# A change to a kernel

A Trainium2 kernel in raw Bass. Each change is traced through the code before it is run; then its result is given, and at the end why.

## The inputs

From the reference program:

~~~python
kernel_name = 'mk_conv_preact_d4_conv_nchw64_r2_c9aec5'
~~~

The reference program's inputs, by name, type and shape:

~~~text
x: float32 [4, 32, 96, 96]
L0_conv_w_qkv: float32 [96, 32]
L0_conv_rel_h: float32 [1, 14, 1, 4]
L0_conv_rel_w: float32 [1, 1, 14, 4]
L1_conv_W_ih: float32 [512, 32]
L1_conv_W_hh: float32 [512, 128]
L1_conv_b_ih: float32 [512]
L1_conv_b_hh: float32 [512]
L1_conv_W_lin: float32 [32, 128]
L1_conv_b_lin: float32 [32]
L2_conv_p_w: float32 [18, 32, 3, 3]
L2_conv_p_b: float32 [18]
L2_conv_m_w: float32 [9, 32, 3, 3]
L2_conv_m_b: float32 [9]
L2_conv_conv_w: float32 [32, 32, 3, 3]
L3_conv_M: float32 [8, 8]
~~~

## The kernel

This version passes the check below. Parts that the changes do not touch are left out, as marked.

~~~python
import itertools
from contextlib import ExitStack
import concourse.bass as bass
from concourse import mybir
F32 = mybir.dt.float32
BF16 = mybir.dt.bfloat16
I32 = mybir.dt.int32
U32 = mybir.dt.uint32
ALU = mybir.AluOpType
ACT = mybir.ActivationFunctionType
AX = mybir.AxisListType
P = 128
B, C, H, W = 4, 32, 96, 96
J = 4
R = H // J
HALO = 3
XR = R + 2 * HALO
GN_EPS = 1e-5
BLOCK = 8
WIN = BLOCK + 2 * HALO
HEADS = 4
D = C // HEADS
# ... lines 23 to 28 stand in the diff
ROWS = NTERM * 2 * D
NT = R // BLOCK
NG = 2 * NT
NU = NG * J
KR = 4
SLOTS = 3
PSLOTS = 4
K_TERMS = (slice(0, 3), slice(3, 5), slice(5, 6))
STORES = 6
HID = 128
CHUNKS = ((0, 8), (8, 24), (24, 48), (48, 96))
CHUNK = max(b - a for a, b in CHUNKS)
LIN = 8
GATE_I = 512 - 2 * W
JOINT = (False, True)
HIST = 16
NTAP = 9
PADW = W + 2
NOFF = 2 * NTAP
NOUT = NOFF + NTAP
BLK = 32
NCOL = W // BLK
TROWS = R + 2
TABLE = TROWS * PADW * J
MROWS = 8
CH = MROWS * NCOL
NCH = R // MROWS
UNITS = R * NCOL
GUNITS = NCOL
NGRP = UNITS // GUNITS
GN = GUNITS * BLK
ADDS = 2
NADD = NGRP // ADDS
SLOTS2 = 4
RING = 6
TURNS = [(r, r + 1) for r in range(1, R + 2, 2)] + [(0,)]
HIGH_ORDER = [i + 1 - 2 * (i % 2) for i in range(len(TURNS) - 2)] + [len(TURNS) - 2]
HIGH_AT = {i: n + 1 for n, i in enumerate(HIGH_ORDER)}
TSTORES = ((1, 9, 4, 6), (9, 17, 8, 10), (17, 24, 12, 12), (24, 26, 13, 13), (0, 1, 14, 13))
BS = 8
PAIR = 2 * BS
# ... lines 70 to 76 stand in the diff
    kind, i = USES[b][s]
    of = {"q": G + 2, "k": G + 2, "v": G + 1, "o": G - 1}[kind]
    return (kind, of, i) if 0 <= of < NG else None
def last_use(G, b, s):
    if s:
        return use_at(G, b, s - 1)
    return use_at(G, b - 1, 2) if b else None
# ... lines 84 to 97 stand in the diff
MISC = misc_order()
NM = len(MISC)
MISC_NUMBER = {use: n for n, use in enumerate(MISC)}
def due_units():
    stages = ((2 * (6 + 3 * NU) + W + PREP_POINTS, 0),
              (6 + 3 * NU, 47), (PREP_POINTS, 55),
              (6 + 3 * NU, 101), (W, 130), (PREP_POINTS, 138),
# ... lines 105 to 113 left out
def convolution_points(due):
    convolve_at, add_at = [], []
    for k in range(B * NGRP):
        at = first_point(due, GUNITS * (k + 1)) + 2
        if k % ADDS == 0 and k:
            at = max(at, add_at[-1] + 1)
        convolve_at.append(at)
        if k % ADDS == ADDS - 1:
            add_at.append(at + 2)
# ... lines 123 to 132 left out
def network(nc, x_in, l0, l1, l2, l3, out):
# ... lines 134 to 137 left out
    tables = [nc.dram_tensor(f"sample_table{p}", [TABLE, 4 * C], F32, kind="Internal").ap() for p in range(B)]
    k_parts = nc.dram_tensor("k_parts", [2, P, NTERM, NB * KEYS], BF16, kind="Internal").ap()
    q_parts = nc.dram_tensor("q_parts", [2, P, NTERM, NB * 2 * QS], BF16, kind="Internal").ap()
    x_parts = nc.dram_tensor("x_parts", [2, P, 3, W, R], BF16, kind="Internal").ap()
    ctx = ExitStack()
    with ctx:
        def sb(name, shape, dt=F32, where=ctx):
            return where.enter_context(nc.sbuf_tensor(name, shape, dt))
        def sem(name):
            return ctx.enter_context(nc.semaphore(name))
        x = sb("x", [P, B, XR, W])
        ident = sb("ident", [P, P])
        quart = sb("quart", [P, P])
        wq = sb("wq", [P, P])
        wk = sb("wk", [P, P])
        wv = sb("wv", [P, P])
        relb = sb("relb", [P, KEYS])
# ... lines 155 to 185 left out
        with ExitStack() as a0:
            strip = sb("strip", [P, 2, WIN, SCOLS], where=a0)
            xwin = sb("xwin", [P, NB, KEYS], where=a0)
            k32 = sb("k32", [P, NB, KEYS], where=a0)
            kp = sb("kp", [P, 3, NB, KEYS], BF16, where=a0)
            q32 = sb("q32", [P, NB, 2, QS], where=a0)
            qp = sb("qp", [P, 3, NB, 2, QS], BF16, where=a0)
            kst = sb("kst", [P, KR, 2, NB, KEYS], BF16, where=a0)
            qst = sb("qst", [P, KR, 2, NB, 2, QS], BF16, where=a0)
            v = sb("v", [HKEYS, 2, NB * 2, J, HEADS, D + 1], where=a0)
            pt = sb("pt", [HKEYS, PSLOTS, 2, 2, 2 * QS], where=a0)
            mx = sb("mx", [P, 2, 2, NB], where=a0)
            mparts = sb("mparts", [2 * NB, 2, 2, P], BF16, where=a0)
            osb = sb("osb", [P, J, BLOCK * NB * BLOCK], where=a0)
            sums_in = sb("sums_in", [P, 2, 2, BLOCK * NB * BLOCK // 2], where=a0)
        with ExitStack() as a1:
            xs = sb("xs", [P, 2, J, W, R], BF16, where=a1)
            xn = sb("xn", [P, 2, CHUNK, R], where=a1)
            part = sb("part", [P, 2, 3, CHUNK, R], BF16, where=a1)
# ... lines 205 to 231 left out
        bank0 = ctx.enter_context(nc.psum_tensor("bank0", [P, 512], F32))
        gates_all = ctx.enter_context(nc.psum_tensor("gates", [P, 2048], F32))
        gates = [gates_all[:, 1024 * i:1024 * (i + 1)] for i in range(2)]
        last = [ctx.enter_context(nc.psum_tensor(f"bank{i}", [P, 512], F32)) for i in range(5, 8)]
        bank = [bank0[:, :]] + [gates[i][:, 512 * h:512 * (h + 1)] for i in range(2) for h in range(2)] + [b[:, :] for b in last]
        out_ps = [bank[0][:, ADDS * GN * i:ADDS * GN * (i + 1)] for i in range(2)]
        mean_ps = bank[0][:, 2 * ADDS * GN:2 * ADDS * GN + 1]
        var_ps = bank[0][:, 2 * ADDS * GN + 1:2 * ADDS * GN + 2]
# ... lines 240 to 245 stand in the diff
        turn_ps = bank[1:5]
        off_ps = bank[5:7]
        t_ps = bank[1:3]
        o_ps = bank[3:5]
        x_loaded = [[sem(f"x_loaded{p}{i}") for i in range(3)] for p in range(B)]
        consts_in = sem("consts_in")
        later_in = sem("later_in")
# ... lines 253 to 271 left out
        win_ready = sem("win_ready")
        misc_done = sem("misc_done")
        k32_ready = sem("k32_ready")
        k_cast = sem("k_cast")
        k_rest = sem("k_rest")
        k_split = sem("k_split")
        q32_ready = sem("q32_ready")
        q_cast = sem("q_cast")
        q_rest = sem("q_rest")
        q_split = sem("q_split")
        v_ready = sem("v_ready")
        parts_stored = [sem(f"parts_stored{i}") for i in range(2)]
# ... lines 284 to 289 stand in the diff
        exp_done = sem("exp_done")
        pv_done = sem("pv_done")
        pv_read = sem("pv_read")
        sums_in_done = sem("sums_in_done")
        recip_done = sem("recip_done")
        quot_done = sem("quot_done")
        x_added = sem("x_added")
# ... lines 297 to 339 left out
        row_multiplied = sem("row_multiplied")
        row_added = sem("row_added")
        out_stored = sem("out_stored")
        MATH = 21
        FIRST_CONSTS = 7
        LATER_CONSTS = 7
        TEMPS = 6
# ... lines 347 to 352 stand in the diff
        @block.sync
        def _(sp):
            def load_x(p):
                for i in range(3):
                    rows = slice((0, 11, 19)[i], (11, 19, XR)[i])
                    sp.dma_start(x[:, p, rows, :], x_in[p, :, rows, :]).then_inc(x_loaded[p][i], 16)
            def store_k(p, G, i):
                GG = NG * p + G
                sp.wait_ge(*((k_cast, 2 * GG + i + 1) if i < 2 else (k_split, GG + 1)))
                terms = K_TERMS[i]
                sp.dma_start(k_parts[G % 2, :, terms, :],
                             kp[:, i].rearrange("p b n -> p (b n)").unsqueeze(1).to_broadcast(
                                 [P, terms.stop - terms.start, NB * KEYS])).then_inc(parts_stored[G % 2], 16)
# ... lines 366 to 370 left out
            def stacks_free(p, G):
                for j in range(KR):
                    wait(sp, stacked[j], 32 * (NG * p + G - 1))
            def load_stack(p, U):
                G, j = U // J, U % J
                sp.wait_ge(parts_stored[G % 2], 16 * STORES * (NG // 2 * p + G // 2 + 1))
                wait(sp, st_done, NB * (NU * p + U - KR + 1))
                for stack, parts in ((kst[0:ROWS, j].rearrange("p a k n -> p a (k n)"), k_parts),
                                     (qst[0:ROWS, j].rearrange("p a k s q -> p a (k s q)"), q_parts)):
                    sp.dma_start(stack, parts[G % 2, C * j:C * (j + 1)].rearrange("(g r) t n -> (r t) g n", r=2 * D)).then_inc(
                        stacked[j], 16)
            def place_maxima(p, U):
                sp.wait_ge(m_split, 2 * (NU * p + U + 1))
                for i in range(2):
                    sp.dma_start(qst[ROWS + i:ROWS + i + 1, U % KR], mparts[0:2 * NB, U % 2, i, :]).then_inc(m_placed[U % KR], 16)
            def attention(p):
                wait(sp, tab_stored, 16 * len(TSTORES) * TABLES_BEFORE[p])
# ... lines 388 to 399 left out
                for U in range(NU):
# ... lines 401 to 463 left out
        def _(pool):
# ... lines 465 to 480 left out
            then(pool.tensor_tensor(bias_a[0:96], bias_a[0:96], bias_b[0:96], ALU.add))
# ... lines 482 to 490 left out
            for p in range(B):
                pool.wait_ge(tab_stored, 16 * len(TSTORES) * (p + 1))
                for u in range(UNITS):
# ... lines 494 to 497 left out
                    wait(pool, reduced, uu - RING + 1)
                    pool.sem_inc(pool_passed, 1)
                    for n in range(NTAP):
                        at = index[:, chunk % SLOTS2, u % CH, n:n + 1].bitcast(U32)
                        pool.indirect_dma_start(
                            out=got[:, uu % RING, n, :], out_offset=None, in_=tables[p],
                            in_offset=bass.IndirectOffsetOnAxis(ap=at, axis=0)).then_inc(gathered[uu % RING], 16)
        @block.scalar
        def _(act):
            gn_count = 0
            for dst, src in ((quart[:, :], quarter), (wk[:, :], w_k), (wq[:, :], w_q), (wv[:, :], w_v), (relb[:, :], rel),
                             (hmask[:, :], head_mask), (ident[:, :], identity)):
                act.dma_start(dst, src).then_inc(consts_in, 16)
            for dst, src in ((wih, w_ih), (bias_a[0:96], b_ih), (bias_b[0:96], b_hh), (ml, m_left), (mr, m_right), (same, same_block)):
                act.dma_start(dst, src).then_inc(temps_in, 16)
            for dst, src in ((hrows[:, :, :, :, :].rearrange("p b k s c -> p (b k s c)"), head_rows),
                             (blin[:, :], b_lin), (wout[:, :, :].rearrange("p t o -> p (t o)"), out_w), (obias[:, :], out_bias)):
                act.dma_start(dst, src).then_inc(later_in, 16)
# ... lines 516 to 521 left out
                act.activation(std[:, :], var_ps, ACT.Sqrt, bias=eps[:, :]).then_inc(gn_std, 1)
                gn_count += 1
                act.wait_ge(gn_ready, gn_count)
            def attention(p):
                def windows(G):
                    act.wait_ge(strip_ready, NG * p + G + 1)
                    if G > 0:
# ... lines 529 to 544 stand in the diff
                    if i == 0:
                        wait(act, parts_stored[(GG - 1) % 2], 16 * STORES * ((GG - 1) // 2 + 1))
                        act.wait_ge(q32_ready, 2 * GG + 2)
                    else:
                        act.wait_ge(q_rest, GG + 1)
                    act.activation(qp[:, i], q32[:, :, :, :], ACT.Copy).then_inc(q_cast, 1)
                def cast_k(G, i):
# ... lines 552 to 558 stand in the diff
                def read_v(G, i):
                    act.wait_ge(misc_done, NM * p + MISC_NUMBER["v", G, i] + 1)
                    if NG * p + G >= 2:
                        act.wait_ge(pv_done, NB * (NU * p + J * (G - 1)))
                    act.activation(v[:, G % 2, 4 * i:4 * i + 4, :, :, 0:D].rearrange("p t b h d -> p t (b h) d"),
                                   misc_ps[0:HKEYS, :].rearrange("p (t m d) -> p t m d", t=4, d=D), ACT.Copy).then_inc(v_ready, 1)
                def read_o(G, i):
                    GG = NG * p + G
                    act.wait_ge(misc_done, NM * p + MISC_NUMBER["o", G, i] + 1)
                    wait(act, x_added, 2 * (GG - 1) + i + 1)
                    act.activation(sums_in[:, i].rearrange("p k n -> p (k n)"), misc_ps[:, 0:NB * QS], ACT.Copy).then_inc(sums_in_done, 1)
                def exps(U, blk):
                    n = NB * (NU * p + U) + blk
                    act.wait_ge(st_done, n + 1)
                    wait(act, pv_done, n - PSLOTS + 1)
                    act.activation(pt[:, n % PSLOTS].rearrange("p a c n -> p (a c n)"), st_ps[n % SLOTS][0:HKEYS, :],
                                   ACT.Exp).then_inc(exp_done, 1)
                normalise()
                if p != 1:
                    act.activation(v[:, :, :, :, :, D:D + 1].rearrange("p l t b h d -> p (l t b h) d"),
                                   ident[0:HKEYS, 0:1].unsqueeze(1).to_broadcast([HKEYS, 2 * NB * 2 * J * HEADS, 1]), ACT.Copy,
# ... lines 580 to 593 left out
                for U in range(NU):
# ... lines 595 to 660 left out
            def prepare(p):
# ... lines 662 to 664 left out
                def low(i):
                    rows = [r for r in TURNS[i] if r < TROWS]
# ... lines 667 to 673 left out
                def offsets(m):
                    n = NCH * p + m
                    wait(act, raw_done, n)
                    for half in range(2):
                        act.wait_ge(off_done, 2 * n + half + 1)
                        ins = act.activation(ot[:, CH // 2 * BLK * half:CH // 2 * BLK * (half + 1)], off_ps[half][:, 0:CH // 2 * BLK],
# ... lines 680 to 700 left out
            def transform(p):
                def normed(r):
                    n = NT * p + r
                    wait(act, row_turned, n - 1)
                    rows = x[:, p, HALO + BS * r:HALO + BS * (r + 1), :].rearrange("p h (c w) -> p c h w", w=PAIR)
# ... lines 706 to 735 left out
        def _(dve):
# ... lines 737 to 741 left out
            def combine(p, kind, records):
# ... lines 743 to 755 left out
                dve.reciprocal(rstd[:, par, kind:kind + 1], std[:, :]).then_inc(gn_step, 1)
                dve.wait_ge(gn_step, 3 * i + 3)
                dve.scalar_tensor_tensor(out=shift[:, par, kind:kind + 1], in0=mean[:, par, kind:kind + 1], scalar=-1.0,
                                         in1=rstd[:, par, kind:kind + 1], op0=ALU.mult, op1=ALU.mult).then_inc(gn_ready, 1)
                gn_count += 1
                dve.wait_ge(gn_ready, gn_count)
            def record(p, kind, k, pixels):
                nonlocal records_made
                dve.bn_stats(stats[:, p % 2, kind, 6 * k:6 * k + 6], pixels).then_inc(stats_done, 1)
                records_made += 1
            def unit(uu):
                slot, chunk = uu % RING, uu // CH % SLOTS2
                k, i = uu // GUNITS, uu % GUNITS
                dve.wait_ge(gathered[slot], 16 * NTAP * (uu // RING + 1))
                corners = got[:, slot, :, :].rearrange("p n (k c) -> p (n k) c", c=C)
                w = weight[:, chunk, uu % CH].rearrange("p n k -> p (n k)").unsqueeze(2).to_broadcast([P, NTAP * 4, C])
                dve.tensor_tensor(corners, corners, w, ALU.mult).then_inc(weighted, 1)
                dve.wait_ge(weighted, uu + 1)
                dve.tensor_tensor(red[:, :, :], got[:, slot, :, 0:2 * C], got[:, slot, :, 2 * C:4 * C], ALU.add).then_inc(reduced, 1)
                dve.wait_ge(reduced, uu + 1)
                wait(dve, samp_turned, uu)
                dve.tensor_tensor(samp[:, :, :], red[:, :, 0:C], red[:, :, C:2 * C], ALU.add).then_inc(summed, 1)
                dve.wait_ge(summed, uu + 1)
                if i == 0:
                    wait(dve, convolved, k - 1)
                dve.transpose(turned[:, k % 2, :, BLK * i:BLK * (i + 1)], samp[:, :, :]).then_inc(samp_turned, 1)
            def add_rows(n):
                p, k = n // NADD, n % NADD
                dve.wait_ge(convolved, ADDS * (n + 1))
                rows = image(p)[:, ADDS * k:ADDS * (k + 1), :].rearrange("p h w -> p (h w)")
                dve.tensor_tensor(rows, out_ps[n % 2], rows, ALU.add).then_inc(rows_added, 1)
                dve.wait_ge(rows_added, n + 1)
                record(p, 3, k, rows)
# ... lines 789 to 798 left out
            def points(n):
                for i in range(n):
                    point()
            def attention(p):
                def load_strip(G):
                    GG = NG * p + G
                    if GG >= 2:
# ... lines 806 to 812 stand in the diff
                    dve.tensor_scalar(strip[:, G % 2, :, to], x[:, p, BLOCK * t:BLOCK * t + WIN, of], rstd[:, p % 2, 0:1],
                                      shift[:, p % 2, 0:1], ALU.mult, ALU.add).then_inc(strip_ready, 1)
                def read_k(G, i):
                    GG = NG * p + G
# ... lines 817 to 824 stand in the diff
                    dve.tensor_tensor(k32[:, :, :], k32[:, :, :], kp[:, 0], ALU.subtract).then_inc(k_rest, 1)
                def split_k(G):
                    GG = NG * p + G
                    dve.wait_ge(k_cast, 2 * GG + 2)
                    dve.tensor_tensor(kp[:, 2], k32[:, :, :], kp[:, 1], ALU.subtract).then_inc(k_split, 1)
                def rest_q(G):
                    GG = NG * p + G
                    dve.wait_ge(q_cast, 2 * GG + 1)
                    dve.tensor_tensor(q32[:, :, :, :], q32[:, :, :, :], qp[:, 0], ALU.subtract).then_inc(q_rest, 1)
                def split_q(G):
                    GG = NG * p + G
                    dve.wait_ge(q_cast, 2 * GG + 2)
                    dve.tensor_tensor(qp[:, 2], q32[:, :, :, :], qp[:, 1], ALU.subtract).then_inc(q_split, 1)
                def row_max(U, j):
                    f = NB * (NU * p + U) + j
                    dve.wait_ge(s_filled, f + 1)
                    dve.tensor_reduce(mx[:, U % 2, j // 3, 2 * (j % 3):2 * (j % 3) + 2],
# ... lines 842 to 851 stand in the diff
                                             op0=ALU.mult, op1=ALU.subtract).then_inc(m_split, 1)
                def read_sums(U):
                    UU = NU * p + U
                    dve.wait_ge(pv_done, NB * (UU + 1))
                    if U >= J:
                        dve.wait_ge(misc_done, NM * p + MISC_NUMBER["o", U // J - 1, 1] + 1)
                    elif p > 0:
                        dve.wait_ge(misc_done, NM * (p - 1) + MISC_NUMBER["o", NG - 1, 1] + 1)
                    dve.tensor_copy(osb[:, U % J, :], pv_ps[:, 0:NB * QS]).then_inc(pv_read, 1)
                def add_attention(G, i):
# ... lines 862 to 867 left out
                    top = BLOCK * (G // 2)
                    rows = image(p)[:, top:top + BLOCK, NB * BLOCK * (G % 2):NB * BLOCK * (G % 2 + 1)].rearrange(
                        "p i (t b j) -> p t b i j", b=2, j=BLOCK)[:, :, i]
                    dve.tensor_tensor(rows, sums_in[:, i, 0, :].rearrange("p (t i j) -> p t i j", i=BLOCK, j=BLOCK), rows,
                                      ALU.add).then_inc(x_added, 1)
                    if G % 2 == 1 and i == 1:
                        dve.wait_ge(x_added, n + 1)
                        for k in range(2):
                            half = top + BLOCK // 2 * k
                            record(p, 1, 2 * (G // 2) + k, image(p)[:, half:half + BLOCK // 2, :].rearrange("p h w -> p (h w)"))
                if p == 0:
                    dve.memset(pv_ps[:, :], 0.0).then_inc(pv_zero, 1)
                wait(dve, tab_stored, 16 * len(TSTORES) * TABLES_BEFORE[p])
                if p != 1:
                    dve.memset(strip[:, 0, :, 0:HALO], 0.0).then_inc(edges_zero, 1)
                    dve.memset(strip[:, 1, :, SCOLS - HALO:SCOLS], 0.0).then_inc(edges_zero, 1)
# ... lines 884 to 887 left out
                combine(p, 0, 6)
                dve.tensor_scalar(x[0:C, p, 0:HALO, :], x[0:C, p, 0:HALO, :], 0.0, mean[0:C, p % 2, 0:1],
                                  ALU.mult, ALU.add).then_inc(pads_mean, 1)
                dve.tensor_scalar(x[P - C:P, p, HALO + R:XR, :], x[P - C:P, p, HALO + R:XR, :], 0.0, mean[P - C:P, p % 2, 0:1],
                                  ALU.mult, ALU.add).then_inc(pads_mean, 1)
                dve.wait_ge(consts_in, 16 * 7)
# ... lines 894 to 907 stand in the diff
                split_q(1)
                split_k(1)
                load_strip(2)
                point()
                for j in range(NB):
                    row_max(0, j)
# ... lines 914 to 922 left out
                for U in range(NU):
                    G, b = U // J, U % J
                    for s in range(3):
# ... lines 926 to 929 left out
                        if ahead < NU:
                            for k in range(2):
                                row_max(ahead, (2 * s + 2 + k) % NB)
                        if s == 2 and U + 2 < NU:
# ... lines 934 to 1049 left out
            def prepare(p):
                def high(i):
                    rows = [r for r in TURNS[i] if r >= 1]
# ... lines 1053 to 1078 left out
            def pixel_math(p, m):
# ... lines 1080 to 1086 left out
                rows, cols = flo[:, :, 0:NTAP], flo[:, :, NTAP:NOFF]
# ... lines 1088 to 1119 left out
            def transform(p):
                def add(r):
                    n = NT * p + r
                    dve.wait_ge(row_multiplied, n + 1)
                    for i, (a, b) in enumerate(HALVES):
                        rows = image(p)[:, BS * r:BS * (r + 1), PAIR * a:PAIR * b].rearrange("p h (c w) -> p c h w", w=PAIR)
# ... lines 1126 to 1153 left out
        def _(pe):
# ... lines 1155 to 1165 left out
            def convolve(k):
                n = k // ADDS
                pe.wait_ge(samp_turned, GUNITS * (k + 1))
                if k % ADDS == 0:
                    wait(pe, rows_added, n)
                at = GN * (k % ADDS)
                for tap in range(NTAP):
                    mm = pe.matmul(out_ps[n % 2][:, at:at + GN], wout[:, tap, :], turned[:, k % 2, tap, :], start=(tap == 0), stop=(tap == NTAP - 1))
                mm.then_inc(convolved, 1)
# ... lines 1175 to 1181 left out
            def points(n):
                for i in range(n):
                    point()
            def attention(p):
                def misc_free(n):
                    if n == 0:
                        wait(pe, sums_in_done, 2 * NG * p)
# ... lines 1189 to 1203 stand in the diff
                    if kind == "v":
                        pe.wait_ge(win_ready, GG + 1)
                        for t in range(4):
                            blk, chunk = (4 * i + t) // 2, t % 2
                            mm = pe.matmul(misc_ps[0:HKEYS, P * t:P * (t + 1)], xwin[:, blk, HKEYS * chunk:HKEYS * (chunk + 1)],
                                           wv[:, :], start=True, stop=True)
                    elif kind == "o":
                        pe.wait_ge(pv_read, NU * p + J * (G + 1))
                        N = BLOCK * NB * BLOCK // 2
                        for k in range(2):
                            for slot in range(2):
                                for j in range(J):
                                    mm = pe.matmul(misc_ps[C * j:C * (j + 1), N * k:N * (k + 1)], hrows[:, i, k, slot, :],
                                                   osb[:, j, :].rearrange("p (t s q) -> p s t q", s=2, q=QS)[:, slot],
# ... lines 1218 to 1238 stand in the diff
                        pe.wait_ge(stacked[U % KR], 32 * (UU // KR + 1))
                    f = NB * UU + j
                    wait(pe, s_read, f - 1)
                    for k in range(2):
                        blk = 2 * (j % 3) + k
                        mm = pe.matmul(s_ps[j % 2][:, KEYS * k:KEYS * (k + 1)],
                                       qst[0:ROWS, U % KR, j // 3, blk].rearrange("p s q -> p (s q)"),
                                       kst[0:ROWS, U % KR, j // 3, blk, :], start=True, stop=True)
                    mm.then_inc(s_filled, 1)
                def turned_scores(U, blk):
                    UU = NU * p + U
                    n = NB * UU + blk
                    if blk == 0:
                        pe.wait_ge(m_placed[U % KR], 32 * (UU // KR + 1))
                    wait(pe, exp_done, n - SLOTS + 1)
                    for pair in range(2):
                        for chunk in range(2):
                            at = P * (2 * pair + chunk)
                            mm = pe.matmul(st_ps[n % SLOTS][0:HKEYS, at:at + P],
                                           kst[0:ROWS + 2, U % KR, pair, blk, HKEYS * chunk:HKEYS * (chunk + 1)],
                                           qst[0:ROWS + 2, U % KR, pair, blk].rearrange("p s q -> p (s q)"), start=True, stop=True)
                    mm.then_inc(st_done, 1)
                def sums(U, s):
                    UU = NU * p + U
                    G, j = U // J, U % J
                    n = NB * UU + 2 * s
                    if s == 0:
                        pe.wait_ge(v_ready, 3 * (NG * p + G) + 3)
                        wait(pe, pv_read, UU)
                    pe.wait_ge(exp_done, n + 2)
                    for chunk in range(2):
                        for k in range(2):
                            for pair in range(2):
                                at = C * (2 * k + pair)
                                mm = pe.matmul(pv_ps[at:at + 2 * (D + 1), 2 * QS * s:2 * QS * (s + 1)],
                                               v[:, G % 2, 2 * (2 * s + k) + chunk, j, 2 * pair:2 * pair + 2, :].rearrange("p h d -> p (h d)"),
                                               pt[:, (n + k) % PSLOTS, pair, chunk, :], start=(chunk == 0), stop=(chunk == 1))
                            if chunk == 1:
                                mm.then_inc(pv_done, 1)
                point()
# ... lines 1279 to 1285 stand in the diff
                        for i in range(3):
                            project("v", 0, i)
                    point()
                pe.wait_ge(ones_in, 16 * CLEARED[p])
                pe.wait_ge(ones_set, CLEARED[p])
                for U in range(3):
                    for j in range(NB if U < 2 else 2):
# ... lines 1293 to 1296 left out
                for blk in range(2):
                    turned_scores(0, blk)
                for U in range(NU):
                    G, b = U // J, U % J
                    for s in range(3):
                        point()
                        ahead = U + 2 + s // 2
                        if ahead < NU:
                            for k in range(2):
                                fill(ahead, (2 * s + 2 + k) % NB)
                        for k in range(2):
                            if s < 2:
                                turned_scores(U, 2 * (s + 1) + k)
                            elif U + 1 < NU:
                                turned_scores(U + 1, k)
                        if s == 2 and U + 2 < NU:
# ... lines 1313 to 1322 left out
            def lstm(pair):
                def gate(a, n):
                    at = (0, GATE_I, 512, 512 + 2 * W)[n]
                    return gates[a][:, at:at + 2 * W]
                def inputs(a, first):
                    tt = W * pair + first
                    if first in [c for c, _ in CHUNKS]:
                        k = [c for c, _ in CHUNKS].index(first)
                        pe.wait_ge(xs_in[k][a], 64 * (pair + 1))
                    wait(pe, ifo_act[a], tt)
                    xin = xs[:, a, :, first:first + 2, :].rearrange("p j t f -> p t j f")
                    for n, g in enumerate((2, 0, 1, 3)):
# ... lines 1335 to 1337 left out
                        mm = pe.matmul(gate(a, n), bw[0:96, w], ones[0:96, 0:2 * W], start=False, stop=(first == 0), skip_group_check=True)
                        if first == 0 and n % 2 == 1:
                            mm.then_inc(g_done[a] if n == 1 else ifo_done[a], 1)
                def recurrence(a, t):
# ... lines 1342 to 1344 left out
                    for n, g in enumerate((2, 0, 1, 3)):
                        w = slice(HID * g, HID * (g + 1))
                        mm = pe.matmul(gate(a, n)[:, h:h + W], whh[:, w], hist[:, a, (t - 1) % HIST, :], start=False, stop=True,
# ... lines 1348 to 1350 left out
                def inputs_joint(first):
# ... lines 1352 to 1358 left out
                    for n, g in enumerate((2, 0, 1, 3)):
# ... lines 1360 to 1363 left out
                        mm = pe.matmul(gate_n, bw[0:96, w], ones[0:96, :], start=False, stop=(first == 0), skip_group_check=True)
# ... lines 1365 to 1368 left out
                def recurrence_joint(t):
                    tt = W * pair + t
                    pe.wait_ge(hid_done[0], tt)
                    for n, g in enumerate((2, 0, 1, 3)):
                        at = 512 * n + 2 * W * (t % 2)
                        mm = pe.matmul(gates_all[:, at:at + 2 * W], whh[:, HID * g:HID * (g + 1)], hist[:, :, (t - 1) % HIST, :],
# ... lines 1375 to 1379 left out
                def linear_joint(g):
                    for a in range(2):
                        wait(pe, lin_added[a], W // LIN * pair + g)
                    at = LIN * g % HIST
                    for j in range(J):
                        mm = pe.matmul(lin_joint[C * j:C * (j + 1), :], wlin[:, :], hist[:, :, at:at + LIN, R * j:R * (j + 1)],
                                       start=True, stop=True)
                    mm.then_inc(lin_done[0], 1)
                def linear(a, g):
                    wait(pe, lin_added[a], W // LIN * pair + g)
                    at = LIN * g % HIST
                    for j in range(J):
                        mm = pe.matmul(lin_ps[a][C * j:C * (j + 1), :], wlin[:, :], hist[:, a, at:at + LIN, R * j:R * (j + 1)],
# ... lines 1393 to 1430 left out
            def prepare(p):
                def turn(i):
# ... lines 1433 to 1436 left out
                    for n, r in enumerate(TURNS[i]):
                        dst = turn_ps[i % 4][0:PADW, 2 * P * n:2 * P * (n + 1)].rearrange("p (j s c) -> p s j c", j=J, c=C)
                        for s in range(2):
                            mm = pe.transpose(dst[:, s], near[:, r, s:s + PADW], ident[:, :])
                    mm.then_inc(tab_turned, 1)
                def offsets(m):
# ... lines 1443 to 1445 left out
                    for half in range(2):
                        wait(pe, off_out, 2 * (n - 1) + half + 1)
                        for tap in range(NTAP):
                            top = MROWS * m + MROWS // 2 * half + tap // 3
                            mm = pe.matmul(off_ps[half][:, 0:CH // 2 * BLK], cw[:, tap, :],
# ... lines 1451 to 1465 left out
            def transform(p):
                def turn(r):
# ... lines 1468 to 1470 left out
                    for c in range(NPAIR):
                        i = c // FIRST
                        mm = pe.transpose(t_ps[i][:, P * (c - FIRST * i):P * (c - FIRST * i + 1)], xr[:, r % 2, c, :], ident[:, :])
                    mm.then_inc(row_turned, 1)
                def multiply(r):
# ... lines 1476 to 1478 left out
                    for c in range(NPAIR):
                        i = c // FIRST
                        mm = pe.matmul(o_ps[i][:, P * (c - FIRST * i):P * (c - FIRST * i + 1)], xt[:, r % 2, c, :], kron[:, :],
# ... lines 1482 to 1523 left out
        return nc.dram_tensor(name, array.shape, mybir.dt.from_np(array.dtype), kind="ExternalInput").ap()
# ... lines 1525 to 1540 left out
        row = (D + 1) * s
# ... lines 1542 to 1549 left out
        rows = np.zeros((96, 4 * HID), np.float32)
        rows[0] = rows[32] = rows[64] = b
# ... lines 1552 to 1578 left out
~~~

## The check

Each version is built for the chip and then run in the instruction-level simulator with its race detector on. The run must end, and the outputs must be finite and agree with the reference within bounds. A version can fail by a data race, a semaphore race, a deadlock, NaN or inf, wrong values, a read of memory that it has not written, or a refusal by the build. The simulator fills memory that was never written with NaN and refuses most reads of bytes that still belong to an earlier tile. The race detector takes semaphore waits and drains, with what follows from them, as order. Queue order serves between TensorE's matmuls and transposes, except in the row-tile case below; on another engine it does not order a compute instruction's write after an earlier compute instruction's read, whatever the distance. It also counts as data races, when nothing orders them, two engines on one PSUM bank and 32-partition quadrant, reads included; two matmuls from different row tiles of one tiling mode into one bank and quadrant; and two Pool instructions in which different Q7 cores both read or both write the same 16 partitions, the cores being counted from each operand's start partition. A wait on an engine's compute instruction covers its earlier compute instructions. Most reads of SBUF or PSUM bytes last written under another tensor's name are refused, padding included.

## Change 1, to the kernel above

~~~diff
--- before.py
+++ after.py
@@ -23,6 +23,7 @@
 NB = 6
 KEYS = WIN * WIN
 HKEYS = KEYS // 2
+HWIN = WIN // 2
 QS = BLOCK * BLOCK
 SCOLS = NB * BLOCK + 2 * HALO
 NTERM = 6
@@ -70,7 +71,7 @@
 NPAIR = W // PAIR
 FIRST = 4
 HALVES = ((0, FIRST), (FIRST, NPAIR))
-USES = ((("q", 0), ("o", 0), ("o", 1)), (("k", 0), ("k", 1)), (("k", 2), ("v", 0)), (("v", 1), ("v", 2)))
+USES = ((("q", 0), ("o", 0), ("o", 1)), (("k", 0), ("k", 1)), (("v", 0), ("v", 1)), (("v", 2),))
 def use_at(G, b, s):
     if s >= len(USES[b]):
         return None
@@ -84,14 +85,11 @@
 def misc_order():
     order = []
     for G in range(2):
-        order += [("k", G, i) for i in range(3)] + [("q", G, 0)]
+        order += [("k", G, i) for i in range(2)] + [("q", G, 0)]
         if G == 0:
             order += [("v", 0, i) for i in range(3)]
-    order += [("max", 0, 0), ("max", 1, 0)]
     for U in range(NU):
         for s in range(3):
-            if s == 2 and U + 2 < NU:
-                order.append(("max", U + 2, 0))
             if use_at(U // J, U % J, s):
                 order.append(use_at(U // J, U % J, s))
     return order + [("o", NG - 1, 0), ("o", NG - 1, 1)]
@@ -240,6 +238,7 @@
         s_ps = bank[1:3]
         st_ps = bank[3:6]
         pv_ps = bank[6]
+        max_ps = bank[6][0:2 * NB, NB * QS:NB * QS + P]
         misc_ps = bank[7]
         lin_ps = [bank[5][:, 0:LIN * R], bank[6][:, 0:LIN * R]]
         lin_joint = bank[5][:, 0:2 * LIN * R]
@@ -284,6 +283,7 @@
         stacked = [sem(f"stacked{i}") for i in range(KR)]
         s_filled = sem("s_filled")
         s_read = sem("s_read")
+        max_done = sem("max_done")
         m_split = sem("m_split")
         m_placed = [sem(f"m_placed{i}") for i in range(KR)]
         st_done = sem("st_done")
@@ -347,6 +347,9 @@
         def wait(eng, s, value):
             if value > 0:
                 eng.wait_ge(s, value)
+        def windows_of(strip_rows):
+            (part, parts), (row, rows), (col, _) = strip_rows.ap
+            return bass.AP(strip_rows.tensor, strip_rows.offset, [[part, parts], [BLOCK * col, NB], [row, rows], [col, WIN]])
         def image(p):
             return x[:, p, HALO:HALO + R, :]
         block = ctx.enter_context(nc.Block())
@@ -529,16 +532,15 @@
                         act.wait_ge(misc_done, NM * p + MISC_NUMBER["v", G - 1, 2] + 1)
                     elif p > 0:
                         act.wait_ge(misc_done, NM * (p - 1) + MISC_NUMBER["v", NG - 1, 2] + 1)
-                    for blk in range(NB):
-                        ins = act.activation(xwin[:, blk, :].rearrange("p (i j) -> p i j", j=WIN),
-                                             strip[:, G % 2, :, BLOCK * blk:BLOCK * blk + WIN], ACT.Copy)
-                    ins.then_inc(win_ready, 1)
+                    act.activation(xwin[:, :, :].rearrange("p b (i j) -> p b i j", j=WIN), windows_of(strip[:, G % 2]),
+                                   ACT.Copy).then_inc(win_ready, 1)
                 def read_q(G):
                     GG = NG * p + G
                     act.wait_ge(misc_done, NM * p + MISC_NUMBER["q", G, 0] + 1)
                     wait(act, q_split, GG)
                     for slot in range(2):
-                        act.activation(q32[:, :, slot, :], misc_ps[:, 0:NB * QS].rearrange("p (k q) -> p k q", q=QS),
+                        act.activation(q32[:, :, slot, :].rearrange("p k (i j) -> p k i j", j=BLOCK),
+                                       misc_ps[:, 0:NB * QS].rearrange("p (i k j) -> p k i j", k=NB, j=BLOCK),
                                        ACT.Copy, scale=hmask[:, slot:slot + 1]).then_inc(q32_ready, 1)
                 def cast_q(G, i):
                     GG = NG * p + G
@@ -552,7 +554,7 @@
                     GG = NG * p + G
                     if i == 0:
                         wait(act, parts_stored[(GG - 1) % 2], 16 * STORES * ((GG - 1) // 2 + 1))
-                        act.wait_ge(k32_ready, 3 * GG + 3)
+                        act.wait_ge(k32_ready, 2 * GG + 2)
                     else:
                         act.wait_ge(k_rest, GG + 1)
                     act.activation(kp[:, i], k32[:, :, :], ACT.Copy).then_inc(k_cast, 1)
@@ -806,7 +808,7 @@
                         of_p, of_G = (p, G - 2) if G >= 2 else (p - 1, NG + G - 2)
                         dve.wait_ge(win_ready, GG - 1)
                         dve.wait_ge(misc_done, NM * of_p + MISC_NUMBER["q", of_G, 0] + 1)
-                        dve.wait_ge(misc_done, NM * of_p + MISC_NUMBER["k", of_G, 2] + 1)
+                        dve.wait_ge(misc_done, NM * of_p + MISC_NUMBER["k", of_G, 1] + 1)
                     to, of = (slice(HALO, SCOLS), slice(0, SCOLS - HALO)) if G % 2 == 0 else \
                              (slice(0, SCOLS - HALO), slice(W - (SCOLS - HALO), W))
                     t = G // 2
@@ -817,8 +819,11 @@
                     dve.wait_ge(misc_done, NM * p + MISC_NUMBER["k", G, i] + 1)
                     if i == 0:
                         wait(dve, k_split, GG)
-                    dve.tensor_tensor(k32[:, 2 * i:2 * i + 2, :], misc_ps[:, 0:2 * KEYS].rearrange("p (k n) -> p k n", n=KEYS),
-                                      relb[:, :].unsqueeze(1).to_broadcast([P, 2, KEYS]), ALU.add).then_inc(k32_ready, 1)
+                    half = slice(HKEYS * i, HKEYS * (i + 1))
+                    dve.tensor_tensor(k32[:, :, half].rearrange("p b (i j) -> p b i j", j=WIN),
+                                      windows_of(misc_ps[:, 0:HWIN * SCOLS].rearrange("p (i j) -> p i j", j=SCOLS)),
+                                      relb[:, half].rearrange("p (i j) -> p i j", j=WIN).unsqueeze(1).to_broadcast([P, NB, HWIN, WIN]),
+                                      ALU.add).then_inc(k32_ready, 1)
                 def rest_k(G):
                     GG = NG * p + G
                     dve.wait_ge(k_cast, 2 * GG + 1)
@@ -842,10 +847,10 @@
                                       s_ps[j % 2][:, 0:2 * KEYS].rearrange("p (k n) -> p k n", n=KEYS), AX.X, ALU.max).then_inc(s_read, 1)
                 def split_max(U):
                     UU = NU * p + U
-                    dve.wait_ge(misc_done, NM * p + MISC_NUMBER["max", U, 0] + 1)
+                    dve.wait_ge(max_done, UU + 1)
                     if UU >= 2:
                         dve.wait_ge(m_placed[(U - 2) % KR], 32 * ((UU - 2) // KR + 1))
-                    src = misc_ps[0:2 * NB, 0:P]
+                    src = max_ps
                     dve.tensor_scalar(mparts[:, U % 2, 0, :], src, -1.0, None, ALU.mult).then_inc(m_split, 1)
                     dve.wait_ge(m_split, 2 * UU + 1)
                     dve.scalar_tensor_tensor(out=mparts[:, U % 2, 1, :], in0=src, scalar=-1.0, in1=mparts[:, U % 2, 0, :],
@@ -894,14 +899,14 @@
                 dve.wait_ge(pads_mean, 2 * (p + 1))
                 for G in range(2):
                     load_strip(G)
-                for i in range(3):
+                for i in range(2):
                     read_k(0, i)
                 rest_q(0)
                 rest_k(0)
                 split_q(0)
                 split_k(0)
                 point()
-                for i in range(3):
+                for i in range(2):
                     read_k(1, i)
                 rest_q(1)
                 rest_k(1)
@@ -1189,15 +1194,13 @@
                         return
                     kind, of, i = MISC[n - 1]
                     if kind == "k":
-                        pe.wait_ge(k32_ready, 3 * (NG * p + of) + i + 1)
+                        pe.wait_ge(k32_ready, 2 * (NG * p + of) + i + 1)
                     if kind == "q":
                         pe.wait_ge(q32_ready, 2 * (NG * p + of) + 2)
                     if kind == "v":
                         pe.wait_ge(v_ready, 3 * (NG * p + of) + i + 1)
                     if kind == "o":
                         pe.wait_ge(sums_in_done, 2 * (NG * p + of) + i + 1)
-                    if kind == "max":
-                        pe.wait_ge(m_split, 2 * (NU * p + of) + 2)
                 def project(kind, G, i):
                     GG = NG * p + G
                     misc_free(MISC_NUMBER[kind, G, i])
@@ -1218,21 +1221,16 @@
                                                    start=(slot == 0), stop=(slot == 1))
                     elif kind == "k":
                         pe.wait_ge(strip_ready, GG + 1)
-                        for k in range(2):
-                            at = BLOCK * (2 * i + k)
-                            mm = pe.matmul(misc_ps[:, KEYS * k:KEYS * (k + 1)], wk[:, :], strip[:, G % 2, :, at:at + WIN],
-                                           start=True, stop=True)
+                        mm = pe.matmul(misc_ps[:, 0:HWIN * SCOLS], wk[:, :], strip[:, G % 2, HWIN * i:HWIN * (i + 1), :], start=True, stop=True)
                     else:
                         pe.wait_ge(strip_ready, GG + 1)
-                        for blk in range(NB):
-                            mm = pe.matmul(misc_ps[:, QS * blk:QS * (blk + 1)], wq[:, :],
-                                           strip[:, G % 2, HALO:HALO + BLOCK, HALO + BLOCK * blk:HALO + BLOCK * (blk + 1)],
-                                           start=True, stop=True)
+                        mm = pe.matmul(misc_ps[:, 0:NB * QS], wq[:, :], strip[:, G % 2, HALO:HALO + BLOCK, HALO:HALO + NB * BLOCK],
+                                       start=True, stop=True)
                     mm.then_inc(misc_done, 1)
                 def maxima(U):
-                    misc_free(MISC_NUMBER["max", U, 0])
+                    wait(pe, m_split, 2 * (NU * p + U))
                     pe.wait_ge(s_read, NB * (NU * p + U + 1))
-                    pe.transpose(misc_ps[0:2 * NB, 0:P], mx[:, U % 2].rearrange("p a k -> p (a k)"), ident[:, :]).then_inc(misc_done, 1)
+                    pe.transpose(max_ps, mx[:, U % 2].rearrange("p a k -> p (a k)"), ident[:, :]).then_inc(max_done, 1)
                 def fill(U, j):
                     UU = NU * p + U
                     if j == 0:
@@ -1279,7 +1277,7 @@
                 combine()
                 pe.wait_ge(edges_zero, 2 * CLEARED[p])
                 for G in range(2):
-                    for i in range(3):
+                    for i in range(2):
                         project("k", G, i)
                     project("q", G, 0)
                     if G == 0:
~~~

### Trace

1. Hunks in order.
   - `HWIN = 7`.
   - `USES` drops ("k",2) and shifts the v uses.
   - `misc_order` has two k entries per G and no max entries.
   - `max_ps` is bank 6, partitions 0:12, columns 384:512.
   - New semaphore `max_done`.
   - New helper `windows_of`.
   - `windows` becomes one ScalarE copy over all six blocks.
   - `read_q` permutes (i k j) to (k i j).
   - `cast_k` waits on `k32_ready` at 2*GG+2.
   - `load_strip` waits on k number 1.
   - `read_k` takes seven window rows of all six blocks.
   - `split_max` waits on `max_done` and reads `max_ps`.
   - The prologue loops run twice instead of three times.
   - `misc_free` counts k by 2 and loses its max clause.
   - `project` uses one matmul for k and one for q.
   - `maxima` waits on `m_split` at 2*UU and writes `max_ps`.

2. Shapes of k. NB=6, WIN=14, KEYS=196, HKEYS=98, SCOLS=54. The matmul for i=0 reads strip rows 0:7, and i=1 reads rows 7:14. Each writes 7*54 = 378 fp32 columns, which fits the 512 of one bank. `windows_of` gives [8,6],[54,7],[1,14]; its largest element is 40+324+13 = 377, inside what was written. The output `k32[:, :, half]` is 6 x 7 x 14, with halves 0:98 and 98:196. `relb[:, half]` is broadcast over the blocks with the same shape. Each operand has three free dimensions, as `add_attention` already uses with `p t i j`. VectorE takes only one tensor from PSUM here. The values agree with the old per-block projection.

3. Window copy. Strip rows step by 54, the helper yields 6 x 14 x 14, and the last element in a row is 40+13 = 53. The output is `p b i j` with the same counts. Partitions stay in dim 0. The single instruction increments `win_ready` once, as before.

4. Shapes of q. The matmul streams strip[HALO:HALO+8, HALO:HALO+48], so column 48*i + 8*k + j. `"p (i k j) -> p k i j"` inverts this and the output is (k, i, j) within each slot. The width is 384. The two increments of `q32_ready` per G still match 2*GG+2.

5. Do the misc counts still close? k32_ready rises by 2 per G. `cast_k` waits for 2*GG+2, and `misc_free` for 2*(NG*p+of)+i+1. `NM` is derived from `MISC`. The uses per steady G are q, k0, k1, v0, v1, v2, o0, o1. v2 sits at b=3, s=0, inside the same G, ahead of the consumer group G+1. k1 sits at b=1, s=1. The hidden PE and consumer calls that use `use_at` follow the table; `last_use` derives from it too. The loops that consume k beyond the prologue are left out, so they are not judged.

6. `max_done` counts. maxima(U) increments once and `split_max` waits for UU+1. maxima waits for `m_split` at 2*UU, which is both reads of the previous unit. For UU=0 the wait is dropped. maxima(1) waits for 2 and maxima(2) for 4. Overwriting `max_ps` is therefore safe, and no cycle shows: split_max(U-1) needs only m_placed of U-3 and max_done of U-1.

7. Accumulation bits in bank 6. The transpose may clear the bank's bits in quadrant 0. `sums` issues chunk 0 with start and chunk 1 without inside one call, and maxima is never between them. The data columns 0:384 and 384:512 are disjoint. Nothing accumulates wrongly.

8. Who shares bank 6, quadrant 0? In `attention`, PE writes it in `sums` (at = 0, partitions 0:18) and in maxima (0:12). There VectorE reads it in `read_sums` (all partitions) and in both instructions of `split_max` (0:12). The Trainium skill's PSUM page says TensorE and VectorE on one bank and quadrant collide even at disjoint columns, so each pair needs an order.

9. maxima against `read_sums`. maxima(U+2) is in trip U at s=2, after sums(U,0), which waits for `pv_read` at UU and so covers read_sums(U-1). read_sums(U) waits for pv_done at 6*(UU+1), which includes the sums of s=2. Whether it follows that matmul or the transpose is settled by PE order in the next step.

10. `split_max` against `sums`. The printed PE loop is: point, fills, turned_scores, then `if s == 2 and U + 2 < NU:`. That condition matches the removed `("max", U + 2, 0)` entry, so its body is the maxima call. No `sums` call is printed before it in the trip, so sums(U,2) comes after maxima(U+2), in lines 1313 to 1322, which are left out and unchanged.
   Take U=4, p=0. PE issues maxima(6), which raises `max_done` to 7. VectorE then reads `max_ps` twice and raises `m_split` to 14. PE goes on to sums(4,2). Its s is not 0, so its only wait is `pe.wait_ge(exp_done, n + 2)` with n = 28, hence 30. Its chunk matmul at k=0, pair=0 writes bank 6, quadrant 0.

11. Does exp_done 30 imply the reads of unit 6? exps(4,5) waits for st_done 30 and pv_done 26. turned_scores(4,·) waits for m_placed of unit 4, which needs m_split of unit 4, not 6. The fills before maxima are fill(7,0) and fill(7,1), f=42 and 43, waiting for s_read 41 and 42. Those are row maxima of unit 6, which precede split_max(6). None covers it.

12. Could a project between them order it? At s=2 only b=0 has a use, ("o",1). Its `misc_free` formerly waited for m_split through `if kind == "max":`. That clause is gone, and misc_free now waits for readers of bank 7 only. For b=1, 2 and 3 there is no use at all. Formerly bank 7 held the maxima, so `sums` needed no such wait. The next wait that covers split_max(6) is maxima(7) or turned_scores(6,0), both later than sums(4,2).

13. The memset of pv_ps at p=0 covers max_ps too. It precedes row_max on VectorE, and maxima waits for s_read, so it is ordered.

14. Weighing. The shapes, the values and the counts close. The shared bank 6 does not: the `split_max` reads and the following `sums` matmul are on different engines with no semaphore between. Bank and quadrant conflicts count as races here. The hidden lines would have to carry a wait that covers these reads, and no printed line shows a reason for one. The forecast is a PSUM bank conflict reported as a data race.

Verdict before the run: it fails with a data race (chance of passing: 17 in 100).

### Result

The version failed with a data race.

~~~text
PsumBankConflict: PSUM bank conflict (core 0): PE WRITE(bank6) and the earlier DVE READ(bank6) both use PSUM bank 6, partitions 0-31, and nothing orders them: the earlier instruction is DVE instruction #50 and engine PE is only synchronized with DVE instructions through #48.
Prior Instruction I-15026 : DVE TensorScalarPtr wait:S[m_split]>=3 out=[dt.bfloat16@mparts_set+384:[[512, 12], [1, 128]]] in=[dt.float32@bank6_set+384:[[512, 12], [1, 128]], -1, dt.bfloat16@mparts_set+256:[[512, 12], [1, 128]]] op0=AluOpType.mult reverse0=False op1=AluOpType.subtract reverse1=False apply_transpose=False is_tensor_scalar_addr=False is_scalar_tensor_tensor=True is_tensor_tensor_scan=False negate_second_output=False  update:S[m_split]++1
Current Instruction I-23800 :  PE Matmult wait:S[exp_done]>=2 out=[dt.float32@bank6_set:[[512, 18], [1, 128]]] in=[dt.float32@pt_set:[[2048, 98], [1, 128]], dt.float32@v_set:[[3456, 98], [1, 18]]] start_tensor_calc=True stop_tensor_calc=False tile_size=(128, 32) tile_position=(0, 0) 
~~~

## Trying a fix

Step 10 found it. DVE instruction #50, waiting for m_split 3, is split_max(1)'s second read; the Matmult waiting for exp_done 2 is sums(0,0), covered only through #48. The repair makes sums wait for every earlier maximum's reads: U + 2 units, one more at s=2, at most NU.

~~~diff
--- before.py
+++ after.py
@@ -1261,4 +1261,5 @@
                     G, j = U // J, U % J
                     n = NB * UU + 2 * s
+                    pe.wait_ge(m_split, 2 * (NU * p + min(U + 2 + s // 2, NU)))
                     if s == 0:
                         pe.wait_ge(v_ready, 3 * (NG * p + G) + 3)
~~~

The wait is 4 at sums(0,0) and 14 at sums(4,2), so both reads of each transposed maximum come before the next matmul into bank 6. The new risk is a deadlock: maxima(U+2) must precede sums(U,2) on PE, and split_max(U+2) must precede read_sums(U) on VectorE. The printed parts of both loops make that likely. The left-out uses of k could still hide a second fault, though the change's counts agree. Chance of passing: 85 in 100.

The patched version passed the check.

The run confirms the added wait in the simulator; the patched version was not run on a chip. The patch cures the fault: both reads end before PE writes bank 6 again. At s=1 the wait only repeats an earlier count. It gives up the overlap of those reads with `sums`, and keeps the whole change. A wait in `maxima` after its transpose is another place, if VectorE's left-out prologue order allows it.

## Why change 1 failed

The rule that decides is on the Trainium skill's PSUM page: two engines on one bank and quadrant need an order, even at disjoint columns. Before the change bank 7 held the maxima, and `misc_free` kept its next PE write behind both reads.

A chip would be harmed whenever the two overlap: by that page it raises `PSUM_COLLISION` and colliding reads mostly return wrong data. How often they would overlap is not run.

The trace in hindsight. The forecast was right. Steps 8 and 10 to 12 decided it. One statement in step 12 is false, though the forecast does not rest on it. The next wait that covers `split_max(6)` is not `maxima(7)` or `turned_scores(6,0)`. If `split_max(6)` is the left-out body of VectorE's `if s == 2 and U + 2 < NU:` in trip 4, then `fill(7,4)` in trip 5 at s=1 already covers it: it waits for `s_read` 45, which is `row_max(7,2)`, issued in trip 5 after `split_max(6)`, and a wait on an engine's compute instruction covers its earlier compute instructions. That wait is still later than `sums(4,2)`, so the conclusion of step 12 holds.

The trace followed a later pair than the reported one, with the same cause. The failing run stopped before it could reach the trace's pair. Step 10 placed the maxima call before `sums(U,2)` by inference from left-out lines, and step 14 kept that doubt. The patched version bears the placement out: its `sums(4,2)` waits for `m_split` 14, which needs `maxima(6)`, so the opposite order on PE would have ended in a deadlock.

The patched version keeps the new k, q and window shapes, which supports steps 2 to 5 in the simulator.

To carry over. When a PSUM result moves to spare columns of another bank, list every access by another engine to that bank and quadrant, and check that some wait, direct or through other waits, orders each pair, starting with the prologue, where a wait such as `wait(pe, pv_read, UU)` drops out at zero.
